# A change to a kernel

A Trainium2 kernel in Tile. Each change is traced through the code before it is run; then its result is given, and at the end why.

## The inputs

From the reference program:

~~~python
kernel_name = 'mk_conv_preact_d4_conv_nchw128_3db239'
~~~

The reference program's inputs, by name, type and shape:

~~~text
x: float32 [4, 128, 128, 128]
L0_conv_offset_w: float32 [27, 128, 3, 3]
L0_conv_offset_b: float32 [27]
L0_conv_weight: float32 [128, 128, 3, 3]
L1_conv_w3: float32 [16, 128, 5, 7]
L1_conv_w4: float32 [16, 16]
L1_conv_w5: float32 [128, 16]
L2_conv_pre_w: float32 [128]
L2_conv_pre_b: float32 [128]
L2_conv_post_w: float32 [128]
L2_conv_post_b: float32 [128]
L2_conv_dw_w: float32 [64, 1, 3, 3]
L2_conv_in_proj_w: float32 [256, 64]
L2_conv_conv_w: float32 [128, 1, 3, 3]
L2_conv_conv_b: float32 [128]
L2_conv_x_proj_w: float32 [4, 36, 128]
L2_conv_dt_w: float32 [4, 128, 4]
L2_conv_dt_b: float32 [4, 128]
L2_conv_A_logs: float32 [512, 16]
L2_conv_Ds: float32 [512]
L2_conv_out_norm_w: float32 [128]
L2_conv_out_norm_b: float32 [128]
L2_conv_out_proj_w: float32 [64, 128]
L3_conv_W: float32 [128, 128, 3, 3]
L3_conv_b: float32 [128]
~~~

## The kernel

This version passes the check below. Parts that the changes do not touch are left out, as marked.

~~~python
from contextlib import ExitStack
import numpy as np
import concourse.bass as bass
import concourse.tile as tile
from concourse import mybir
from concourse.masks import make_identity
from concourse._compat import with_exitstack
F32 = mybir.dt.float32
I32 = mybir.dt.int32
U32 = mybir.dt.uint32
AF = mybir.ActivationFunctionType
ALU = mybir.AluOpType
PSUM = bass.MemoryType.PSUM
DRAM = bass.MemoryType.DRAM
P = 128
H = 128
W = 128
HW = H * W
R = 4
N = R * W
NBLK = H // R
KK = 9
NST = 16
NDIR = 4
DTR = 4
HALF = P // 2
Q = 32
NG = 4
GN_EPS = 1e-5
PRE_EPS = 1e-6
OUT_EPS = 1e-5
MAX_OFF = max(H, W) / 4.0
THETA = 0.7
TW = W + 1
ROWS = 16
BPS = ROWS // R
SB = 8
BPB = SB // R
LOG_EXP = "natural_log_exp_and_others"
V_PREW, V_PREB, V_POSTW, V_POSTB, V_CONVB, V_ONW, V_ONB, V_B3 = range(8)
V_DTB = 8
V_DS = 12
NVEC = 16
def taps():
    order = [4] + [t for t in range(9) if t != 4]
    return [(t, t // 3 - 1, t % 3 - 1) for t in order]
def span(shift, n):
    lo, hi = max(0, -shift), n - max(0, shift)
    return slice(lo, hi), slice(lo + shift, hi + shift)
def row_span(y0, shift, top, rows=R):
    lo, hi = max(0, -(y0 + shift)), min(rows, H - (y0 + shift))
    if lo >= hi:
        return None
    return slice(lo, hi), slice(y0 + lo + shift - top, y0 + hi + shift - top)
def keep_order(tc, started):
    last = {}
    for ins in tc.nc.cur_bb.bb.instructions[started:]:
        before = last.get(ins.engine)
        if before is not None:
            tc.add_manual_dep(
                ins,
                before,
                mybir.DependencyInfo(mybir.DependencyClass.NoSync, mybir.DependencyReason.DATA),
                reason="in order",
            )
        last[ins.engine] = ins.name
MORE = None
def weave(n, order, ready=lambda t: True):
    total = n + max(step[0] for group in order for step in group if step is not MORE)
    for t in range(total):
# ... lines 71 to 78 left out
                    more = step[1](t - step[0])
                    left = left if more is None else more
            yield (t + (k + 1) / len(order)) / total
        for _ in left:
            pass
@with_exitstack
def conv_preact_kernel(ctx: ExitStack, tc: tile.TileContext, a: dict, nb: int):
    nc = tc.nc
    x_in, out = a["x"], a["out"]
    const = ctx.enter_context(tc.tile_pool(name="const", bufs=1))
    small = ctx.enter_context(tc.tile_pool(name="small", bufs=2))
    dram = ctx.enter_context(tc.tile_pool(name="dram", bufs=2, space=DRAM))
    hp = ctx.enter_context(tc.tile_pool(name="sch", bufs=4))
    bp = ctx.enter_context(tc.tile_pool(name="scb", bufs=2))
    sp = ctx.enter_context(tc.tile_pool(name="scp", bufs=2))
    pss = ctx.enter_context(tc.tile_pool(name="scps", bufs=1, space=PSUM))
    psb = ctx.enter_context(tc.tile_pool(name="bgps", bufs=1, space=PSUM))
    def load(pool, src, shape, name, **kw):
        t = pool.tile(shape, F32, name=name, **kw)
        nc.sync.dma_start(t, src)
        return t
    def bank(which, name):
        return psb.tile([P, N], F32, name=name, tag=f"bank{which}")
    waiting = []
    def store(dst, src, after=3, of=None):
        waiting.append([after, of, dst, src])
    def stored(of):
        return all(w[1] is not of for w in waiting)
    def tick():
        for w in waiting:
            w[0] -= 1
        while waiting and waiting[0][0] <= 0:
            nc.sync.dma_start(*waiting.pop(0)[2:])
    def flush():
        while waiting:
            nc.sync.dma_start(*waiting.pop(0)[2:])
    ident = const.tile([P, P], F32, name="ident")
    make_identity(nc, ident)
    started = len(tc.nc.cur_bb.bb.instructions)
    nc.scalar.preload_act_table_set(LOG_EXP)
    gmat = load(const, a["gmat"], [P, P], "gmat_sb")
    jmat = load(const, a["jmat"], [P, P], "jmat_sb")
    cmat = load(const, a["cmat"], [P, P], "cmat_sb")
    gather = load(const, a["gather"], [P, NG, P], "gather_sb")
    xbc = load(const, a["xbc"], [P, NDIR, P], "xbc_sb")
    vec = load(const, a["vec"], [P, NVEC], "vec_sb")
    def col(i):
        return vec[:, i : i + 1]
    def eps_col(value, name):
        t = const.tile([P, 1], F32, name=name)
        nc.vector.memset(t, value)
        return t
    gn_eps = eps_col(GN_EPS, "gn_eps")
    pre_eps = eps_col(PRE_EPS, "pre_eps")
    out_eps = eps_col(OUT_EPS, "out_eps")
    minus = eps_col(-1.0, "minus")
    zero = const.tile([P, 2 * P], F32, name="zero")
    nc.vector.memset(zero, 0.0)
    xdt = load(const, a["xdt"], [DTR, NDIR, P], "xdt_sb")
    dtt = load(const, a["dtt"], [DTR, NDIR, P], "dtt_sb")
    wd = const.tile([P, NDIR, P], F32, name="wd")
    for k in range(NDIR):
        pw = bank(0, "pwd")
        nc.tensor.matmul(pw[:, 0:P], xdt[:, k, :], dtt[:, k, :], start=True, stop=True)
        nc.scalar.copy(wd[:, k, :], pw[:, 0:P])
    neg_a = load(const, a["alog"], [P, NDIR, NST], "neg_a")
    nc.scalar.activation(neg_a, neg_a, AF.Exp)
    nc.vector.tensor_scalar_mul(neg_a, neg_a, -1.0)
    ds = const.tile([P, 1], F32, name="ds")
    nc.vector.reduce_sum(ds, vec[:, V_DS : V_DS + NDIR], axis=mybir.AxisListType.X)
    def blk(t, i):
        return t[:, i * N : (i + 1) * N]
    def rows_of(t, y, n):
        return t[:, y * W : (y + n) * W].rearrange("p (r w) -> p r w", w=W)
    def flat(t):
        return t.rearrange("p r w -> p (r w)")
    def rsqrt(dst, src, eps):
        nc.scalar.activation(dst, src, AF.Ln, bias=eps)
        nc.scalar.activation(dst, dst, AF.Exp, scale=-0.5)
    def gn_affine(stats):
        mv = small.tile([P, 2], F32, name="mv")
        nc.vector.bn_aggr(mv, stats)
        pm = bank(0, "pm")[:, 0:1]
        nc.tensor.matmul(pm, gmat, mv[:, 0:1], start=True, stop=True)
        d = small.tile([P, 1], F32, name="gnd")
        nc.vector.tensor_sub(d, mv[:, 0:1], pm)
        e = small.tile([P, 1], F32, name="gne")
        nc.vector.scalar_tensor_tensor(e, d, d, mv[:, 1:2], ALU.mult, ALU.add)
        pv = bank(1, "pv")[:, 0:1]
        nc.tensor.matmul(pv, gmat, e, start=True, stop=True)
        sc = small.tile([P, 1], F32, name="gnscale")
        rsqrt(sc, pv, gn_eps)
        sh = small.tile([P, 1], F32, name="gnshift")
        nc.vector.scalar_tensor_tensor(sh, pm, -1.0, sc, ALU.mult, ALU.mult)
        return sc, sh
    def new_stats(b, layer):
        return small.tile([P, NBLK, 6], F32, name=f"stats_{b}_{layer}", tag="stats", bufs=3)
    def image(name, parts=P):
        return dram.tile([parts, HW], F32, name=name)
    def layer0_table(st):
        xb = x_in[st["b"]].rearrange("c h w -> c (h w)")
        stats = new_stats(st["b"], 0)
        table = dram.tile([TW * TW, 4 * P], F32, name="table")
        tv = table.rearrange("(y x) (q c) -> y x q c", x=TW, q=4)
        xnd = image("xnd")
        with ExitStack() as s:
            lp = s.enter_context(tc.tile_pool(name="l0l", bufs=2))
            got = {}
            def fetch(j):
                got[j] = load(lp, xb[:, 2 * j * N : 2 * (j + 1) * N], [P, 2 * N], "xst", bufs=3)
            def measure(j):
                for i in range(2):
                    nc.vector.bn_stats(stats[:, 2 * j + i, :], blk(got[j], i))
            for f in weave(NBLK // 2, [[(0, fetch)], [(2, measure)]]):
                yield 0.25 * f
            sc, sh = gn_affine(stats)
            for y, q in ((0, 0), (H, 2)):
                dst = tv[y, :, q : q + 2, :].rearrange("x q c -> x (q c)")
                nc.sync.dma_start(dst[0:W], zero[0:W])
                nc.sync.dma_start(dst[W : W + 1], zero[0:1])
            for x, q, y in ((0, 0, 1), (W, 1, 1), (0, 2, 0), (W, 3, 0)):
                nc.sync.dma_start(tv[y : y + H, x, q, :], zero[:, 0:P])
            yield 0.25
            def fetch_block(i):
                got["x", i] = load(lp, blk(xb, i), [P, N], "xt", bufs=4)
            def normalise(i):
                got["n", i] = xn = lp.tile([P, N], F32, name="xn", bufs=3)
                nc.scalar.activation(xn, got["x", i], AF.Identity, bias=sh, scale=sc)
                store(blk(xnd, i), xn)
            def turn(i):
                got["t", i] = pt = bank(i % 2, "pt")
                for r in range(R):
                    nc.tensor.transpose(
                        pt[:, r * P : (r + 1) * P], got["n", i][:, r * W : (r + 1) * W], ident
                    )
            def put(i):
                y = i * R
                gt = lp.tile([P, R, P], F32, name="gt", bufs=4)
                nc.scalar.copy(gt, got["t", i])
                for q in range(4):
                    ty, tx = y + 1 - q // 2, 1 - q % 2
                    store(
                        tv[ty : ty + R, tx : tx + W, q, :].rearrange("y x c -> x y c"), gt
                    )
            for f in weave(NBLK, [[(4, put)], [(0, fetch_block), (2, normalise)], [(3, turn)]]):
                yield 0.25 + 0.75 * f
            flush()
        st["table"], st["xn"] = table, xnd
    def layer0(st):
# ... lines 228 to 230 left out
        with ExitStack() as s:
            wp = s.enter_context(tc.tile_pool(name="l0w", bufs=1))
            ow = load(wp, a["ow"], [P, KK, Q], "ow_sb")
            ob = load(wp, a["ob"].partition_broadcast(P), [P, Q], "ob_sb")
            w0 = load(wp, a["w0"], [P, KK, P], "w0_sb")
            xbase = load(wp, a["xbase"], [P, KK], "xbase_sb")
            gp = s.enter_context(tc.tile_pool(name="l0g", bufs=4))
            pp = s.enter_context(tc.tile_pool(name="l0p", bufs=2))
            mp = s.enter_context(tc.tile_pool(name="l0m", bufs=1))
            def floor_weights(pos, tag):
                shape = [P, ROWS * KK]
                whole = mp.tile(shape, I32, name=f"whole{tag}")
                nc.vector.tensor_copy(whole, pos)
                low = mp.tile(shape, F32, name=f"low{tag}")
                nc.vector.tensor_copy(low, whole)
                over = mp.tile(shape, F32, name=f"over{tag}")
# ... lines 247 to 249 left out
                frac = mp.tile(shape, F32, name=f"frac{tag}")
                nc.vector.tensor_sub(frac, pos, low)
                held = mp.tile(shape, F32, name=f"held{tag}")
# ... lines 253 to 259 left out
            def fetch_strip(j):
                y0 = j * ROWS
                top, end = max(0, y0 - 1), min(H, y0 + ROWS + 1)
                xs = pp.tile([P, ROWS + 2, W], F32, name="xs", bufs=1)
                nc.sync.dma_start(xs[:, 0 : end - top, :], rows_of(xnd, top, end - top))
                ybase = pp.tile([P, ROWS, KK], F32, name="ybase")
                nc.sync.dma_start(ybase, a["ybase"][y0 : y0 + ROWS].partition_broadcast(P))
                got["s", j] = xs, ybase, top
            def positions(j):
                y0 = j * ROWS
                xs, ybase, top = got["s", j]
                po = bank(3, "po")
                po3 = po.rearrange("p (r w) -> p r w", w=W)
                jobs = [[] for _ in range(BPS)]
# ... lines 274 to 285 left out
                pos_c = mp.tile([P, N], F32, name="pos_c")
                nc.scalar.copy(pos_c, po)
                yield
                pt = bank(3, "ptp")
                for r in range(R):
                    nc.tensor.transpose(pt[:, r * P : (r + 1) * P], pos_c[:, r * W : (r + 1) * W], ident)
                yield
                off = mp.tile([P, ROWS, Q], F32, name="off")
# ... lines 294 to 299 left out
                mask = mp.tile([P, ROWS, KK], F32, name="mask")
# ... lines 301 to 303 left out
                for axis in range(2):
                    pos = mp.tile([P, ROWS, KK], F32, name=f"pos{axis}")
# ... lines 306 to 320 left out
                idx = pp.tile([P, ROWS * KK], U32, name="idx")
                nc.vector.tensor_scalar(idx, hy, float(TW + 1), None, ALU.add)
                yield
                wt = pp.tile([P, 4, ROWS * KK], F32, name="wt")
# ... lines 325 to 327 left out
            def where(n):
                i, k = divmod(n, KK)
                return i, k, i // BPS, i % BPS
            def gather(n):
                i, k, j, q = where(n)
                if k == 0:
                    got["x", i] = load(pp, blk(xb, i), [P, N], "xres", bufs=3)
                idx = got["i", j][1]
                got["g", n] = g = gp.tile([P, R, 4, P], F32, name="g")
# ... lines 337 to 344 left out
            def weigh_low(c):
                def one(n):
                    i, k, j, q = where(n)
                    wv, g = got["i", j][0], got["g", n]
                    if c == 0:
                        got["w", n] = pw = bank(2, "pw0")
                    for r in range(R):
                        nc.scalar.activation(
                            pw[:, r * P : (r + 1) * P] if c == 0 else g[:, r, c, :],
                            g[:, r, c, :], AF.Copy, scale=wv[:, r, q, k, c : c + 1],
                        )
                return one
            def weigh(n):
                i, k, j, q = where(n)
                wv, g = got["i", j][0], got.pop(("g", n))
                pw = got.pop(("w", n)).rearrange("p (r c) -> p r c", r=R)
                for c in (1, 2):
                    nc.vector.tensor_add(pw, pw, g[:, :, c, :])
                got["v", n] = v = gp.tile([P, R, P], F32, name="v", bufs=2)
                for r in range(R):
                    nc.vector.scalar_tensor_tensor(
                        v[:, r, :], g[:, r, 3, :], wv[:, r, q, k, 3:4], pw[:, r, :], ALU.mult, ALU.add
                    )
            def turn(n):
                v = got.pop(("v", n))
                got["t", n] = pst = bank(1, "pst")
                for r in range(R):
                    nc.tensor.transpose(pst[:, r * P : (r + 1) * P], v[:, r, :], ident)
            def copy(n):
                got["c", n] = smp = pp.tile([P, N], F32, name="smp")
                nc.scalar.copy(smp, got.pop(("t", n)))
            def project(n):
                i, k, j, q = where(n)
                if k == 0:
                    got["a", i] = bank(0, "acc")
                nc.tensor.matmul(got["a", i], w0[:, k, :], got.pop(("c", n)), start=k == 0, stop=k == KK - 1)
            def add(n):
                i, k, j, q = where(n)
                if k < KK - 1:
                    return
                x1 = pp.tile([P, N], F32, name="x1")
                nc.vector.tensor_add(x1, got.pop(("a", i)), got.pop(("x", i)))
                nc.vector.bn_stats(stats_out[:, i, :], x1)
                store(blk(keep, i), x1)
            per, strips = BPS * KK, H // ROWS
            ahead = {}
            def look(n):
                j, m = divmod(n, per)
                if m == 0 and j + 1 < strips:
                    fetch_strip(j + 1)
                    ahead[j + 1] = positions(j + 1)
                if m > 1:
                    next(ahead.get(j + 1, iter(())), None)
                if m == per - 1:
                    for _ in ahead.get(j + 1, ()):
                        pass
# ... lines 401 to 410 left out
    def layer1(st):
        M = 7 * 16
        x1d, stats = st["x1"], st["stats1"]
        keep, stats_out = image("x2d"), new_stats(st["b"], 2)
        with ExitStack() as s:
            wp = s.enter_context(tc.tile_pool(name="l1w", bufs=1))
            pp = s.enter_context(tc.tile_pool(name="l1p", bufs=2))
# ... lines 418 to 422 left out
            w54 = wp.tile([M, P], F32, name="w54")
            nc.scalar.copy(w54, pw[0:M, 0:P])
            moved = []
            for n in range(2):
                t = wp.tile([M, SB, W], F32, name=f"moved{n}")
# ... lines 428 to 431 left out
            def strip(i):
                y0 = i // BPB * SB
                return max(0, y0 - 4), min(H, y0 + SB + 4)
            def fetch(i):
                if i % BPB == 0:
                    top, end = strip(i)
                    got["x", i // BPB] = xr = pp.tile([P, SB + 8, W], F32, name="xr")
                    nc.sync.dma_start(xr[:, 0 : end - top, :], rows_of(x1d, top, end - top))
            def normalise(i):
                j = i // BPB
                top, end = strip(i)
                if i % BPB == 0:
                    got["n", j] = pp.tile([P, SB + 8, W], F32, name="xn1", bufs=3)
                half = (end - top + 1) // 2
                o = slice(0, half) if i % BPB == 0 else slice(half, end - top)
                for y in range(o.start, o.stop, R):
                    sl = slice(y, min(y + R, o.stop))
                    nc.scalar.activation(
                        got["n", j][:, sl, :], got["x", j][:, sl, :], AF.Identity, bias=sh, scale=sc
                    )
            def rows_in(i):
                xn, top = got["n", i // BPB], strip(i)[0]
                got["p", i] = p1 = bank(i % 2 * 2, "p1")[0:M].rearrange("p (r w) -> p r w", w=W)
                use = [(ky, row_span(i * R, 2 * ky - 4, top)) for ky in (2, 0, 1, 3, 4)]
                use = [x for x in use if x[1] is not None]
                for n, (ky, (o, f)) in enumerate(use):
                    nc.tensor.matmul(
                        p1[:, o, :], w3[:, ky, :], xn[:, f, :], start=n == 0, stop=n == len(use) - 1
                    )
                    yield
            def copy(i):
                j, q = divmod(i, BPB)
                if q == 0:
                    got["t", j] = pp.tile([M, SB, W], F32, name="t")
                nc.scalar.copy(got["t", j][:, q * R : (q + 1) * R, :], got.pop(("p", i)))
            def move(i):
                j, q = divmod(i, BPB)
                if q == BPB - 1:
                    for kx in range(7):
                        o, f = span(3 * kx - 9, W)
                        part = slice(kx * 16, (kx + 1) * 16)
                        store(moved[j % 2][part, :, o], got["t", j][part, :, f])
            def fetch_block(i):
                got["r", i] = load(pp, blk(x1d, i), [P, N], "xr1", bufs=4)
            def columns_in(i):
                j, q = divmod(i, BPB)
                got["q", i] = p2 = bank(1, "p2")
                nc.tensor.matmul(
                    p2, w54, flat(moved[j % 2][:, q * R : (q + 1) * R, :]), start=True, stop=True
                )
            def add(i):
                x2 = pp.tile([P, N], F32, name="x2")
                nc.vector.tensor_add(x2, got.pop(("q", i)), got.pop(("r", i)))
                nc.vector.bn_stats(stats_out[:, i, :], x2)
                store(blk(keep, i), x2)
            order = [[(0, fetch), (5, copy)], [(4, rows_in), MORE], [MORE], [(9, add)], [MORE],
                     [(2, normalise), MORE], [MORE], [(8, columns_in)], [(5, move), (6, fetch_block)]]
            yield from weave(NBLK, order)
            flush()
        st["x2"], st["stats2"] = keep, stats_out
    def layer2_pre(st):
        CH = 32
        x2d, stats = st["x2"], st["stats2"]
        zd, yd = image("zd"), image("yd", HALF)
        urow, ucol = image("urow"), image("ucol")
        st["z"], st["y1"], st["u"], st["out"] = zd, yd, (urow, ucol), 0
        low = slice(0, HALF)
        with ExitStack() as s:
            wp = s.enter_context(tc.tile_pool(name="l2w", bufs=1))
            pp = s.enter_context(tc.tile_pool(name="l2p", bufs=2))
            inx = load(wp, a["inx"], [P, P], "inx_sb")
            inz = load(wp, a["inz"], [P, P], "inz_sb")
            eye2 = load(wp, a["eye2"], [P, HALF], "eye2_sb")
            convw = wp.tile([P, 6, P], F32, name="convw_sb")
            for h in range(2):
                nc.sync.dma_start(convw[h * HALF : (h + 1) * HALF], a["convw"][h].partition_broadcast(HALF))
            dww = load(wp, a["dww"], [P, 6], "dww_sb")
            yield 0.0
            diag = wp.tile([P, 6, HALF], F32, name="diag")
# ... lines 511 to 515 left out
            cms = wp.tile([P, P], F32, name="cms")
            nc.vector.tensor_scalar_mul(cms, cmat, sc)
            pb = bank(0, "pb0")[:, 0:1]
            nc.tensor.matmul(pb, cmat, sh, start=True, stop=True)
            shc = wp.tile([P, 1], F32, name="shc")
            nc.scalar.copy(shc, pb)
            yield 0.0
            got = {}
            def fetch(i):
                got["x", i] = load(pp, blk(x2d, i), [P, N], "xr2", bufs=3)
            def centre(i):
                got["d", i] = pd = bank(2, "pd2")
                nc.tensor.matmul(pd, cms, got.pop(("x", i)), start=True, stop=True)
            def square(i):
                pd = got.pop(("d", i))
                got["d", i] = d = pp.tile([P, N], F32, name="d2", bufs=3)
                nc.scalar.activation(d, pd, AF.Identity, bias=shc)
                got["s", i] = sq = pp.tile([P, N], F32, name="sq2", bufs=3)
                nc.scalar.activation(sq, pd, AF.Square, bias=shc)
            def spread_variance(i):
                got["v", i] = pv = bank(3, "pv2")
                nc.tensor.matmul(pv, jmat, got["s", i], start=True, stop=True)
            def invert(i):
                rsqrt(got["s", i], got.pop(("v", i)), pre_eps)
            def scale(i):
                d = got["d", i]
                nc.gpsimd.tensor_mul(d, d, got.pop(("s", i)))
            def window(i):
                if ("w", i) not in got:
                    got["w", i] = a, b = [
                        pp.tile([P, R + 2, W], F32, name=f"win{h}", bufs=4) for h in range(2)
                    ]
                    for edge, row in ((0, 0), (NBLK - 1, R + 1)):
                        if i == edge:
                            nc.gpsimd.memset(a[HALF:P, row, :], 0.0)
                            nc.gpsimd.memset(b[low, row, :], 0.0)
                return got["w", i]
            def affine(i):
# ... lines 554 to 559 left out
                for m, to, of in jobs:
                    for t, part in zip(window(m), (slice(HALF, P), low)):
                        nc.scalar.activation(
                            t[part, to, :], d[part, of, :], AF.Identity,
                            bias=vec[part, V_PREB : V_PREB + 1], scale=vec[part, V_PREW : V_PREW + 1],
                        )
            def shift(i):
                a, b = got["w", i]
                store(a[low, 1 : R + 2, :], a[HALF:P, 0 : R + 1, :], 2, a)
                store(b[HALF:P, 1 : R + 2, :], b[low, 0 : R + 1, :], 2, b)
            def convolve(i):
                a, b = got["w", i]
                if not (stored(a) and stored(b)):
                    flush()
                got["u", i] = px = bank(0, "px")
                got["y", i] = py = bank(1, "py")
                px3 = px.rearrange("p (r w) -> p r w", w=W)
                py3 = py[low].rearrange("p (r w) -> p r w", w=W)
# ... lines 578 to 586 left out
            def copy(i):
                j, q = divmod(i, BPB)
                if q == 0:
                    got["us", j] = pp.tile([P, SB, W], F32, name="u2")
                    got["zs", j] = pp.tile([P, SB, W], F32, name="z2")
                sl = slice(q * R, (q + 1) * R)
                nc.scalar.activation(
                    flat(got["us", j][:, sl, :]), got.pop(("u", i)), AF.Identity, bias=col(V_CONVB)
                )
                yt = pp.tile([HALF, N], F32, name="yt")
                nc.scalar.copy(yt, got.pop(("y", i))[low])
                store(blk(yd, i), yt)
            def gate(i):
                got["z", i] = pz = bank(2, "pz")
                nc.tensor.matmul(pz, inz, flat(got.pop(("w", i))[0][:, 1 : R + 1, :]), start=True, stop=True)
            def finish_strip(i):
                j, q = divmod(i, BPB)
                z = got["zs", j]
                nc.scalar.copy(flat(z[:, q * R : (q + 1) * R, :]), got.pop(("z", i)))
                if q < BPB - 1:
                    return
# ... lines 608 to 618 left out
                if y0 % CH == 0:
                    got["c"] = pp.tile([P, W, CH], F32, name="cols", bufs=1)
                o = y0 % CH
                nc.scalar.copy(got["c"][:, :, o : o + SB].rearrange("p w h -> p h w"), u)
                if (y0 + SB) % CH == 0:
                    c0 = y0 + SB - CH
                    store(
                        ucol.rearrange("p (w h) -> p w h", h=H)[:, :, c0 : c0 + CH], got["c"]
                    )
            order = [[(6, convolve), (0, fetch), (2, centre)], [MORE], [MORE], [MORE], [(2, square)],
                     [MORE], [MORE], [(3, spread_variance)], [MORE], [MORE], [(3, invert)], [MORE],
                     [MORE], [(4, affine), (5, shift)], [MORE], [MORE], [(3, scale)], [MORE], [],
                     [(6, copy)], [(6, gate)], [], [(6, finish_strip), MORE], [MORE], [MORE]]
            yield from weave(NBLK, order)
            flush()
        st["out"] = NBLK + 1
    def scan(st, pull):
        us = st["u"]
        st["y"] = ys = (image("yrow"), image("ycol"))
        seq = []
        for k in (0, 1, 3, 2):
# ... lines 640 to 644 left out
        def fetch(t):
            if t < len(seq):
                k, i, _, _ = seq[t]
                while st["out"] < (i + 1 if k == 0 else NBLK + 1):
                    pull()
                    tick()
                if not stored(us[0]):
                    flush()
                blocks[t]["u"] = load(sp, blk(us[k % 2], i), [P, N], "u", bufs=2)
        def prepare(t):
            k, i, back, second = seq[t]
            c = blocks[t]
            if k not in carries:
                carries[k] = small.tile([P, NST], F32, name="carry")
                nc.vector.memset(carries[k], 0.0)
            u = c["u"]
            pdt = pss.tile([P, N], F32, name="pdt", tag="dub")
            nc.tensor.matmul(pdt, wd[:, k, :], u, start=True, stop=True)
            yield
            dtb = col(V_DTB + k)
            e = sp.tile([P, N], F32, name="e", bufs=1)
            nc.scalar.activation(e, pdt, AF.Abs, bias=dtb)
            steps = sp.tile([P, 2, N], F32, name="steps")
            delta, du = steps[:, 0, :], steps[:, 1, :]
            nc.scalar.activation(delta, pdt, AF.Relu, bias=dtb)
            yield
            nc.scalar.activation(e, e, AF.Exp, scale=-1.0)
            yield
            one_e = sp.tile([P, N], F32, name="one_e", bufs=1)
            nc.scalar.activation(one_e, e, AF.Identity, bias=1.0)
            yield
            px = pss.tile([P, N], F32, name="pxbc", tag="dub")
            nc.tensor.matmul(px, xbc[:, k, :], u, start=True, stop=True)
            ln = sp.tile([P, N], F32, name="ln", bufs=1)
            nc.scalar.activation(ln, one_e, AF.Ln)
            yield
            nc.scalar.activation(one_e, one_e, AF.Identity, bias=minus)
            bc = sp.tile([2 * NST, N], F32, name="bc")
            nc.scalar.copy(bc, px[0 : 2 * NST])
            c["bc"] = bcd = dram.tile([2, NST, N], F32, name="bcd", bufs=4)
            store(bcd.rearrange("j s t -> (j s) t"), bc)
            yield
            nc.gpsimd.tensor_sub(e, e, one_e)
            yield
            nc.gpsimd.tensor_add(ln, ln, e)
            yield
            nc.gpsimd.tensor_add(delta, delta, ln)
            yield
            nc.gpsimd.tensor_mul(du, delta, u)
            c["steps"] = sd = dram.tile([P, 2 * N], F32, name="stepsd", bufs=4)
            store(sd, steps.rearrange("p j t -> p (j t)"))
        def spread_steps(t, g):
            blocks[t]["p", g] = p = sp.tile([P, 2, N], F32, name="spread", bufs=3)
            src = blocks[t]["steps"][g * Q : (g + 1) * Q]
            nc.sync.dma_start(
                p.rearrange("p j t -> p (j t)"), src.unsqueeze(1).to_broadcast([Q, P // Q, 2 * N])
            )
        def inputs_up(t, g):
            blocks[t]["pdu", g] = p = pss.tile([P, N], F32, name="dub", tag="dub")
            nc.scalar.copy(p, blocks[t]["p", g][:, 1, :])
        def spread_states(t, what):
            blocks[t][what] = p = bp.tile([P, NG, N], F32, name=what)
            src = blocks[t]["bc"][("bb", "cb").index(what)].rearrange("(s n) t -> s (n t)", n=NG)
            nc.sync.dma_start(
                p.rearrange("p n t -> p (n t)"), src.unsqueeze(0).to_broadcast([Q, P // Q, NG * N])
            )
        def decay(t, g, ng):
            k = seq[t][0]
            n = g * NG + ng
            pa = pss.tile([P, N], F32, name="pa", bufs=2)
            nc.scalar.activation(pa, blocks[t]["p", g][:, 0, :], AF.Exp, scale=neg_a[:, k, n : n + 1])
            blocks[t]["a", n] = pa
        def sums(t, g, half):
            c = blocks[t]
            k, i, back, second = seq[t]
            if g == 0 and half == 0:
                c["y"] = pss.tile([P, N], F32, name="yacc")
            for ng in (2 * half, 2 * half + 1):
                last = g == NG - 1 and ng == NG - 1
                nc.tensor.matmul(
                    c["y"], gather[:, g, :], c["h", g][:, ng, :],
                    start=g == 0 and ng == 0, stop=last and not second,
                )
            if last and second:
                nc.tensor.matmul(c["y"], ident, c["before"], start=False, stop=True)
        def finish(t):
            k, i, back, second = seq[t]
            y = sp.tile([P, N], F32, name="y")
            nc.scalar.copy(y, blocks[t]["y"])
            store(blk(ys[k % 2], i), y, of=ys)
            blocks[t] = None
            st["summed"] = t + 1 - 3 * NBLK
        def outputs(t, g, half):
            k, i, back, second = seq[t]
            h, cb = blocks[t]["h", g], blocks[t]["cb"]
            end = 0 if back else N - 1
            sl = slice(2 * half, 2 * half + 2)
            n = g * NG + 2 * half
            nc.scalar.copy(carries[k][:, n : n + 2].unsqueeze(2), h[:, sl, end : end + 1])
            nc.gpsimd.tensor_mul(h[:, sl, :], h[:, sl, :], cb[:, sl, :])
        for t in range(2):
            fetch(t)
        for t in range(2):
            for _ in prepare(t):
                pass
            fetch(t + 2)
        flush()
        for what in ("bb", "cb"):
            spread_states(0, what)
        for g in range(2):
            spread_steps(0, g)
        inputs_up(0, 0)
        decay(0, 0, 0)
        slots = len(seq) * NST
        for t, (k, i, back, second) in enumerate(seq):
            c = blocks[t]
            carry = carries[k]
            more = prepare(t + 2) if t + 2 < len(seq) else iter(())
            if t > 0:
                fetch(t + 3)
            for g in range(NG):
                then = (t, g + 1) if g + 1 < NG else (t + 1, 0)
                soon = (t, g + 2) if g + 2 < NG else (t + 1, g + 2 - NG)
                before = (t, g - 1) if g else (t - 1, NG - 1)
                c["h", g] = h = hp.tile([P, NG, N], F32, name="h")
                nc.vector.tensor_tensor(
                    h, c["pdu", g].unsqueeze(1).to_broadcast([P, NG, N]), c["bb"], ALU.mult
                )
                if before[0] >= 0:
                    outputs(*before, 1)
                if soon[0] < len(seq):
                    spread_steps(*soon)
                decay(t, g, 1)
                if g == 1:
                    if t + 1 < len(seq):
                        spread_states(t + 1, "bb")
                if g == 2 and t + 1 < len(seq):
                    spread_states(t + 1, "cb")
                if g == 3 and second:
                    c["before"] = load(sp, blk(ys[k % 2], i), [P, N], "before")
                for ng in range(NG):
                    n = g * NG + ng
                    if ng == 1:
                        decay(t, g, 2)
                        if g == 1 and t > 0:
                            finish(t - 1)
                    if ng == 2:
                        outputs(t, g, 0)
                        decay(t, g, 3)
                        if then[0] < len(seq):
                            inputs_up(*then)
                        if before[0] >= 0:
                            sums(*before, 0)
                    if ng == 3:
                        if before[0] >= 0:
                            sums(*before, 1)
                    o, f = h[:, ng, :], c["a", n]
                    if back:
# ... lines 803 to 805 left out
                        decay(*then, 0)
                    next(more, None)
                    yield (t * NST + n + 1) / slots
            for _ in more:
                pass
        t = len(seq) - 1
        outputs(t, NG - 1, 1)
        sums(t, 3, 0)
        sums(t, 3, 1)
        finish(t)
        flush()
    def layer2_post(st):
        CH = 16
        keep, stats_out = image("x3d"), new_stats(st["b"], 3)
        yrow, ycol = st["y"]
        urow = st["u"][0]
        with ExitStack() as s:
            wp = s.enter_context(tc.tile_pool(name="l2tw", bufs=1))
            lp = s.enter_context(tc.tile_pool(name="l2tl", bufs=3))
            pp = s.enter_context(tc.tile_pool(name="l2tp", bufs=2))
            outt = load(wp, a["outt"], [P, P], "outt_sb")
            event = load(wp, a["event"], [P, HALF], "event_sb")
            cmd = wp.tile([P, P], F32, name="cmd")
            nc.vector.tensor_scalar_mul(cmd, cmat, ds)
            po = bank(0, "po0")
            nc.tensor.matmul(po[:, 0:P], outt, cmat, start=True, stop=True)
            ow_w = wp.tile([P, P], F32, name="ow_w")
            nc.vector.tensor_scalar_mul(ow_w, po[:, 0:P], col(V_ONW))
            ow_b = wp.tile([P, P], F32, name="ow_b")
            nc.vector.tensor_scalar_mul(ow_b, po[:, 0:P], col(V_ONB))
            pe = bank(1, "pe0")
            nc.tensor.matmul(pe[0:HALF, 0:P], event, cmat, start=True, stop=True)
            evc = wp.tile([HALF, P], F32, name="evc")
            nc.scalar.copy(evc, pe[0:HALF, 0:P])
            got = {}
            def fetch(i):
                y = i * R // CH * CH
                if got.get("from") != y:
                    got["from"] = y
                    got["c"] = lp.tile([P, W, CH], F32, name="ycols", bufs=2)
                    nc.sync.dma_start(
                        got["c"], ycol.rearrange("p (w h) -> p w h", h=H)[:, :, y : y + CH]
                    )
                got["in", i] = (
                    got["c"],
                    load(lp, blk(yrow, i), [P, N], "yrl"),
                    load(lp, blk(urow, i), [P, N], "url"),
                )
            def fetch_gate(i):
                got["z", i] = load(lp, blk(st["z"], i), [P, N], "zl", bufs=5)
                got["y", i] = load(lp, blk(st["y1"], i), [HALF, N], "yl", bufs=5)
            def fetch_skip(i):
                got["x", i] = load(lp, blk(st["x2"], i), [P, N], "xl", bufs=4)
            def centre(i):
                cols, yr, ur = got.pop(("in", i))
                got["p", i] = pd = bank(0, "pd3")
                nc.tensor.matmul(pd, cmat, yr, start=True, stop=False)
                nc.tensor.matmul(pd, cmd, ur, start=False, stop=False)
                o = i * R % CH
                nc.tensor.matmul(
                    pd.rearrange("p (r w) -> p r w", w=W), cmat,
                    cols[:, :, o : o + R].rearrange("p w h -> p h w"), start=False, stop=True,
                )
            def square(i):
                p = got.pop(("p", i))
                got["d", i] = d = pp.tile([P, N], F32, name="d3", bufs=3)
                nc.scalar.copy(d, p)
                got["s", i] = sq = pp.tile([P, N], F32, name="sq3", bufs=3)
                nc.scalar.activation(sq, p, AF.Square)
            def spread_variance(i):
                got["v", i] = pv = bank(1, "pv3")
                nc.tensor.matmul(pv, jmat, got["s", i], start=True, stop=True)
            def invert(i):
                rsqrt(got["s", i], got.pop(("v", i)), out_eps)
            def gated(i):
                d = got["d", i]
                nc.gpsimd.tensor_mul(d, d, got.pop(("s", i)))
                nc.gpsimd.tensor_mul(d, d, got["z", i])
            def project(i):
                got["q", i] = pj = bank(2, "pj3")
                nc.tensor.matmul(pj, ow_w, got.pop(("d", i)), start=True, stop=False)
                nc.tensor.matmul(pj, ow_b, got.pop(("z", i)), start=False, stop=False)
                nc.tensor.matmul(pj, evc, got.pop(("y", i)), start=False, stop=True)
            def square_out(i):
                p = got.pop(("q", i))
                got["e", i] = d = pp.tile([P, N], F32, name="d4", bufs=4)
                nc.scalar.copy(d, p)
                got["t", i] = sq = pp.tile([P, N], F32, name="sq4", bufs=3)
                nc.scalar.activation(sq, p, AF.Square)
            def spread_out(i):
                got["w", i] = pv = bank(3, "pv4")
                nc.tensor.matmul(pv, jmat, got["t", i], start=True, stop=True)
            def invert_out(i):
                rsqrt(got["t", i], got.pop(("w", i)), pre_eps)
            def scale(i):
                d = got["e", i]
                nc.gpsimd.tensor_mul(d, d, got.pop(("t", i)))
            def affine(i):
                d = got["e", i]
                nc.scalar.activation(d, d, AF.Identity, bias=col(V_POSTB), scale=col(V_POSTW))
            def add(i):
                d = got.pop(("e", i))
                nc.gpsimd.tensor_add(d, d, got.pop(("x", i)))
                got["o", i] = d
            def measure(i):
                d = got.pop(("o", i))
                nc.vector.bn_stats(stats_out[:, i, :], d)
                store(blk(keep, i), d)
            def r(what):
                return lambda n: what(NBLK - 1 - n)
            def ready(n):
                return st["summed"] > min(n, NBLK - 1) and stored(st["y"])
# ... lines 918 to 921 left out
            yield from weave(NBLK, order, ready)
            flush()
        st["x3"], st["stats3"] = keep, stats_out
    def layer3(st):
        x3d, stats = st["x3"], st["stats3"]
        ob = out[st["b"]].rearrange("c h w -> c (h w)")
        with ExitStack() as s:
            wp = s.enter_context(tc.tile_pool(name="l3w", bufs=1))
            pp = s.enter_context(tc.tile_pool(name="l3p", bufs=2))
            w = load(wp, a["w_l3"], [P, KK, P], "w_l3_sb")
            for t in (1, 3, 5, 7):
                nc.vector.tensor_scalar_add(w[:, t, :], w[:, t, :], -THETA)
            nc.vector.tensor_scalar_add(w[:, 4, :], w[:, 4, :], 4.0 * THETA)
            edge = wp.tile([P, P], F32, name="edge")
# ... lines 936 to 938 left out
            def strip(i):
                y0 = i // BPB * SB
                return max(0, y0 - 1), min(H, y0 + SB + 1)
            def fetch(i):
                if i % BPB == 0:
                    top, end = strip(i)
                    got["x", i // BPB] = xr = pp.tile([P, SB + 2, W], F32, name="xr3", bufs=4)
                    nc.sync.dma_start(xr[:, 0 : end - top, :], rows_of(x3d, top, end - top))
            def normalise(i):
                j = i // BPB
                top, end = strip(i)
                if i % BPB == 0:
                    got["n", j] = pp.tile([P, SB + 2, W], F32, name="xn3", bufs=3)
                half = (end - top + 1) // 2
                o = slice(0, half) if i % BPB == 0 else slice(half, end - top)
                nc.scalar.activation(
                    got["n", j][:, o, :], got["x", j][:, o, :], AF.Identity, bias=sh, scale=sc
                )
            def convolve(i):
                y, top = i * R, strip(i)[0]
                xn = got["n", i // BPB]
                got["p", i] = p = bank(i % 3, "p3").rearrange("p (r w) -> p r w", w=W)
                jobs = []
                for t, ty, tx in taps():
# ... lines 963 to 975 left out
            def add(i):
                y, top = i * R, strip(i)[0]
                o = pp.tile([P, N], F32, name="o")
                at = slice(y - top, y - top + R)
                nc.vector.scalar_tensor_tensor(
                    o, flat(got.pop(("p", i))), col(V_B3), flat(got["x", i // BPB][:, at, :]), ALU.add, ALU.add
                )
                store(blk(ob, i), o)
            order = [[(0, fetch), (4, convolve), MORE], [MORE], [MORE], [MORE], [(5, add)], [MORE], [MORE],
                     [(2, normalise)], [MORE], [MORE], [MORE], [MORE], [MORE]]
            yield from weave(NBLK, order)
            flush()
    def chain(parts):
        total = sum(w for _, w in parts)
        done = 0.0
        for stage, w in parts:
            for f in stage:
                yield None if f is None else (done + w * f) / total
            done += w
    def rest(stage, when):
        first = 0.0
        while not when():
            first = next(stage)
            tick()
        return ((f - first) / (1.0 - first) for f in stage)
    def drain(gen):
        for _ in gen:
            tick()
    def together(main, side):
        at = 0.0
        def pull():
            nonlocal at
            f = next(side, 1.0)
            at = at if f is None else f
            return f is not None
        for f in main(pull):
            while at < f and pull():
                pass
            tick()
        drain(side)
    sts = [{"b": b} for b in range(nb)]
    last = nb - 1
    def head(b):
        return [(layer0_table(sts[b]), 12), (layer0(sts[b]), 28), (layer1(sts[b]), 14), (layer2_pre(sts[b]), 36)]
    def tail(b):
        return [(layer2_post(sts[b]), 16), (layer3(sts[b]), 22)]
    first = head(0)
    drain(chain(first[:3]))
    begun = rest(first[3][0], lambda: sts[0].get("out", 0) >= 10)
    for b in range(nb):
        side = [(begun, 18)] if b == 0 else tail(b - 1)
        if b < last:
            side += head(b + 1)
        else:
            side = [(stage, 2.5 * w) for stage, w in side] + [(layer2_post(sts[b]), 33)]
        together(lambda pull: scan(sts[b], pull), chain(side))
    drain(layer3(sts[last]))
    keep_order(tc, started)
def layouts(i):
    def c(v):
        return np.ascontiguousarray(v)
    def taps_first(w):
        o, ci, kh, kw = w.shape
        return c(w.transpose(1, 2, 3, 0).reshape(ci, kh * kw, o))
    def rows(v, top, shape):
        z = np.zeros(shape, v.dtype)
        z[top : top + v.shape[0]] = v
        return z
# ... lines 1044 to 1053 left out
    x["w4"] = c(np.tile(i["L1_conv_w4"], (1, 7)))
    x["w5"] = c(i["L1_conv_w5"].T)
    x["inx"] = c(np.tile(i["L2_conv_in_proj_w"][:P].T, (2, 1)))
    x["inz"] = rows(i["L2_conv_in_proj_w"][P:].T, HALF, (P, P))
    cw, dw = i["L2_conv_conv_w"].reshape(P, KK).T, i["L2_conv_dw_w"].reshape(HALF, KK)
    x["convw"] = c(np.stack([rows(cw[0:3], 0, (6, P)), cw[3:9]]))
    x["dww"] = c(np.concatenate([dw[:, 3:9], rows(dw[:, 0:3].T, 0, (6, HALF)).T], axis=0))
    xp = i["L2_conv_x_proj_w"]
    x["xdt"] = c(xp[:, :DTR].transpose(1, 0, 2))
    x["dtt"] = c(i["L2_conv_dt_w"].transpose(2, 0, 1))
    x["xbc"] = np.zeros((P, NDIR, P), f)
    x["xbc"][:, :, 0 : 2 * NST] = xp[:, DTR:].transpose(2, 0, 1)
    al = i["L2_conv_A_logs"].reshape(NDIR, NG, Q, P // Q, NG)
    x["alog"] = c(al.transpose(2, 3, 0, 1, 4).reshape(P, NDIR, NST))
    ow = np.zeros((P, P), f)
    ow[:, 1::2] = i["L2_conv_out_proj_w"].T
    x["outt"] = c(ow.T)
    x["w_l3"] = taps_first(i["L3_conv_W"])
    v = [i[n] for n in ("L2_conv_pre_w", "L2_conv_pre_b", "L2_conv_post_w", "L2_conv_post_b", "L2_conv_conv_b",
                        "L2_conv_out_norm_w", "L2_conv_out_norm_b", "L3_conv_b")]
    x["vec"] = c(np.stack(v + list(i["L2_conv_dt_b"]) + list(i["L2_conv_Ds"].reshape(NDIR, P)), axis=1))
    x["gmat"] = np.kron(np.eye(P // 4, dtype=f), np.full((4, 4), 0.25, f))
    x["jmat"] = np.full((P, P), 1.0 / P, f)
    x["cmat"] = eye - x["jmat"]
    x["gather"] = np.zeros((P, NG, P), f)
    for g in range(NG):
        x["gather"][:, g, g * Q : (g + 1) * Q] = np.repeat(np.eye(Q, dtype=f), P // Q, axis=0)
    x["event"] = c((np.repeat(np.eye(HALF, dtype=f), 2, axis=1) * (np.arange(P) % 2 == 0).astype(f)).T)
    x["eye2"] = np.tile(np.eye(HALF, dtype=f), (2, 1))
    x["ybase"] = (np.arange(H)[:, None] - 1 + ka // 3).astype(f)
# ... lines 1084 to 1086 left out
def kernel(**inputs):
    import concourse.bacc as _bacc
    import concourse.tile as _tile
    from concourse import mybir as _mybir
    from concourse.bass_utils import run_bass_kernel_spmd as _run
    arrays = layouts({k: np.asarray(v) for k, v in inputs.items()})
    nc = _bacc.Bacc("TRN2", target_bir_lowering=False, num_devices=1)
    args, feed = {}, {}
    for name, v in arrays.items():
        feed[f"in_{name}_dram"] = v
        args[name] = nc.dram_tensor(f"in_{name}_dram", v.shape, _mybir.dt.from_np(v.dtype), kind="ExternalInput").ap()
    args["out"] = nc.dram_tensor("out_0_dram", arrays["x"].shape, F32, kind="ExternalOutput").ap()
    with _tile.TileContext(nc) as tc:
        conv_preact_kernel(tc, args, arrays["x"].shape[0])
    r = _run(nc, [feed], core_ids=[0])
    return r.results[0]["out_0_dram"]
~~~

## The check

Each version is built for the chip and then run in the instruction-level simulator with its race detector on. The run must end, and the outputs must be finite and agree with the reference within bounds. A version can fail by a data race, a semaphore race, a deadlock, NaN or inf, wrong values, a read of memory that it has not written, or a refusal by the build. The simulator fills memory that was never written with NaN and refuses most reads of bytes that still belong to an earlier tile. Tile gives a tile its slot at its first write; tiles of one tag take their slots in the order in which the code first writes them, while other ready work may be reordered; a deadlock over slots is found when the kernel is built.

## Change 1, to the kernel above

~~~diff
--- before.py
+++ after.py
@@ -88,9 +88,6 @@
     const = ctx.enter_context(tc.tile_pool(name="const", bufs=1))
     small = ctx.enter_context(tc.tile_pool(name="small", bufs=2))
     dram = ctx.enter_context(tc.tile_pool(name="dram", bufs=2, space=DRAM))
-    hp = ctx.enter_context(tc.tile_pool(name="sch", bufs=4))
-    bp = ctx.enter_context(tc.tile_pool(name="scb", bufs=2))
-    sp = ctx.enter_context(tc.tile_pool(name="scp", bufs=2))
     pss = ctx.enter_context(tc.tile_pool(name="scps", bufs=1, space=PSUM))
     psb = ctx.enter_context(tc.tile_pool(name="bgps", bufs=1, space=PSUM))
     def load(pool, src, shape, name, **kw):
@@ -134,13 +131,17 @@
     minus = eps_col(-1.0, "minus")
     zero = const.tile([P, 2 * P], F32, name="zero")
     nc.vector.memset(zero, 0.0)
-    xdt = load(const, a["xdt"], [DTR, NDIR, P], "xdt_sb")
-    dtt = load(const, a["dtt"], [DTR, NDIR, P], "dtt_sb")
     wd = const.tile([P, NDIR, P], F32, name="wd")
-    for k in range(NDIR):
-        pw = bank(0, "pwd")
-        nc.tensor.matmul(pw[:, 0:P], xdt[:, k, :], dtt[:, k, :], start=True, stop=True)
-        nc.scalar.copy(wd[:, k, :], pw[:, 0:P])
+    with tc.tile_pool(name="steps", bufs=1) as wp:
+        xdt = load(wp, a["xdt"], [DTR, NDIR, P], "xdt_sb")
+        dtt = load(wp, a["dtt"], [DTR, NDIR, P], "dtt_sb")
+        for k in range(NDIR):
+            pw = bank(0, "pwd")
+            nc.tensor.matmul(pw[:, 0:P], xdt[:, k, :], dtt[:, k, :], start=True, stop=True)
+            nc.scalar.copy(wd[:, k, :], pw[:, 0:P])
+    hp = ctx.enter_context(tc.tile_pool(name="sch", bufs=4))
+    bp = ctx.enter_context(tc.tile_pool(name="scb", bufs=2))
+    sp = ctx.enter_context(tc.tile_pool(name="scp", bufs=2))
     neg_a = load(const, a["alog"], [P, NDIR, NST], "neg_a")
     nc.scalar.activation(neg_a, neg_a, AF.Exp)
     nc.vector.tensor_scalar_mul(neg_a, neg_a, -1.0)
@@ -664,7 +665,7 @@
             dtb = col(V_DTB + k)
             e = sp.tile([P, N], F32, name="e", bufs=1)
             nc.scalar.activation(e, pdt, AF.Abs, bias=dtb)
-            steps = sp.tile([P, 2, N], F32, name="steps")
+            steps = sp.tile([P, 2, N], F32, name="steps", bufs=1)
             delta, du = steps[:, 0, :], steps[:, 1, :]
             nc.scalar.activation(delta, pdt, AF.Relu, bias=dtb)
             yield
@@ -679,7 +680,7 @@
             nc.scalar.activation(ln, one_e, AF.Ln)
             yield
             nc.scalar.activation(one_e, one_e, AF.Identity, bias=minus)
-            bc = sp.tile([2 * NST, N], F32, name="bc")
+            bc = sp.tile([2 * NST, N], F32, name="bc", bufs=1)
             nc.scalar.copy(bc, px[0 : 2 * NST])
             c["bc"] = bcd = dram.tile([2, NST, N], F32, name="bcd", bufs=4)
             store(bcd.rearrange("j s t -> (j s) t"), bc)
@@ -729,7 +730,7 @@
                 nc.tensor.matmul(c["y"], ident, c["before"], start=False, stop=True)
         def finish(t):
             k, i, back, second = seq[t]
-            y = sp.tile([P, N], F32, name="y")
+            y = sp.tile([P, N], F32, name="y", bufs=1)
             nc.scalar.copy(y, blocks[t]["y"])
             store(blk(ys[k % 2], i), y, of=ys)
             blocks[t] = None
@@ -747,6 +748,7 @@
         for t in range(2):
             for _ in prepare(t):
                 pass
+            flush()
             fetch(t + 2)
         flush()
         for what in ("bb", "cb"):
@@ -781,7 +783,7 @@
                 if g == 2 and t + 1 < len(seq):
                     spread_states(t + 1, "cb")
                 if g == 3 and second:
-                    c["before"] = load(sp, blk(ys[k % 2], i), [P, N], "before")
+                    c["before"] = load(sp, blk(ys[k % 2], i), [P, N], "before", bufs=1)
                 for ng in range(NG):
                     n = g * NG + ng
                     if ng == 1:
@@ -815,7 +817,7 @@
         finish(t)
         flush()
     def layer2_post(st):
-        CH = 16
+        CH = 32
         keep, stats_out = image("x3d"), new_stats(st["b"], 3)
         yrow, ycol = st["y"]
         urow = st["u"][0]
@@ -852,10 +854,10 @@
                     load(lp, blk(urow, i), [P, N], "url"),
                 )
             def fetch_gate(i):
-                got["z", i] = load(lp, blk(st["z"], i), [P, N], "zl", bufs=5)
-                got["y", i] = load(lp, blk(st["y1"], i), [HALF, N], "yl", bufs=5)
+                got["z", i] = load(lp, blk(st["z"], i), [P, N], "zl", bufs=4)
+                got["y", i] = load(lp, blk(st["y1"], i), [HALF, N], "yl", bufs=4)
             def fetch_skip(i):
-                got["x", i] = load(lp, blk(st["x2"], i), [P, N], "xl", bufs=4)
+                got["x", i] = load(lp, blk(st["x2"], i), [P, N], "xl", bufs=3)
             def centre(i):
                 cols, yr, ur = got.pop(("in", i))
                 got["p", i] = pd = bank(0, "pd3")
@@ -1016,9 +1018,9 @@
     sts = [{"b": b} for b in range(nb)]
     last = nb - 1
     def head(b):
-        return [(layer0_table(sts[b]), 12), (layer0(sts[b]), 28), (layer1(sts[b]), 14), (layer2_pre(sts[b]), 36)]
+        return [(layer0_table(sts[b]), 11), (layer0(sts[b]), 27), (layer1(sts[b]), 13), (layer2_pre(sts[b]), 33)]
     def tail(b):
-        return [(layer2_post(sts[b]), 16), (layer3(sts[b]), 22)]
+        return [(layer2_post(sts[b]), 20), (layer3(sts[b]), 24)]
     first = head(0)
     drain(chain(first[:3]))
     begun = rest(first[3][0], lambda: sts[0].get("out", 0) >= 10)
@@ -1027,7 +1029,7 @@
         if b < last:
             side += head(b + 1)
         else:
-            side = [(stage, 2.5 * w) for stage, w in side] + [(layer2_post(sts[b]), 33)]
+            side = [(stage, 2.2 * w) for stage, w in side] + [(layer2_post(sts[b]), 33)]
         together(lambda pull: scan(sts[b], pull), chain(side))
     drain(layer3(sts[last]))
     keep_order(tc, started)
~~~

### Trace

1. Hunks in order.
 - Pools `sch`, `scb`, `scp` open later. `xdt`/`dtt` move from `const` to a new pool `steps`, closed after four matmuls.
 - In `prepare`, `steps` and `bc` go from 2 slots to 1. In `finish`, `y` goes to 1.
 - A `flush()` is added between `prepare(t)` and `fetch(t + 2)` in the scan preamble.
 - `before` goes to 1 slot.
 - `layer2_post` has CH 16→32, so `ycols` is [128,128,32]. `zl` and `yl` go 5→4, `xl` 4→3.
 - Pacing weights change in `head`, `tail` and the last `side`.

2. Does the short-lived pool lose `xdt` before use? The writers are the two loads into `wp` tiles. The readers are the four `nc.tensor.matmul(pw[:, 0:P], xdt[:, k, :], dtt[:, k, :], ...)`, all inside the `with`. The result `wd` is in `const`, written there by `nc.scalar.copy(wd[:, k, :], ...)`, and it outlives the pool. Pools opened next may take the same bytes, and their tiles then wait for the matmuls through tracked dependencies. The matmul waits on nothing later than itself: its inputs are the two loads and bank 0. The nesting is a proper stack, since `hp`, `bp` and `sp` open only after `wp` closes. `neg_a` joining `const` afterwards is no new situation, because const tiles were already made after later pools opened. Closed by the `with` block's extent.

3. `steps` with one slot, preamble. `prepare(0)` runs to its end and queues `store(sd, steps...)` in `waiting`; no DMA exists yet. `prepare(1)` then writes the single slot with `nc.scalar.activation(delta, pdt, AF.Relu, ...)`. Would that write have to wait on a DMA issued after it? The new `flush()` follows `for _ in prepare(t): pass`, so both stores of block 0 (`bc` and `steps`) enter the sync queue before `fetch(2)` and before `prepare(1)`. Every wait points backward in program order. After `prepare(1)` the same flush runs again, before `prepare(2)`.

4. `steps` and `bc` in the loop. `more = prepare(t + 2)`, with one `next` per slot, 16 slots per block. By count of yields: `pdt` at slot 0, the Relu write of `steps` at slot 1, the `bc` copy and its store at slot 5, and the last multiply and its `store(sd, ...)` at slot 9. `together` ticks once per scan yield and `store` has after=3, so that store is issued by the tick of slot 11. FIFO holding does not delay it, because every entry ahead is older and has at most 3. The next Relu write is slot 1 of block t+1, well behind. For `bc`, the store is issued around slot 7 and the next copy comes at slot 5 of the next block. The first trip (t=0 building block 2), a middle trip (t=60) and the last (t=125 building 127) are alike. For t=126 and 127 `more` is empty. The next image starts after the scan's closing `flush()`.

5. `y` with one slot. `finish(t - 1)` runs at g=1, ng=1, which is slot 5. Its store leaves by slot 7, and the next write is slot 5 of the following block. Last: `finish(126)` is at slot 5 of block 127, and `finish(127)` comes after the loop, eleven slots later, so the store already stands ahead. The final `flush()` sends block 127's.

6. `before` with one slot. It is loaded at g=3 (before slot 12) when `second`, and read by `nc.tensor.matmul(c["y"], ident, c["before"], ...)` in `sums(t, 3, 1)`, at g=0, ng=3 of block t+1 (slot 3). The next load is at slot 12 of block t+1, so the read precedes it in program order. For block 64, the load at slot 12 could read the just-finished end of pass 1. That row's store comes from `finish(63)` at slot 5 and is issued by slot 7, ahead of the load. The last reader, `sums(127,3,1)`, follows the loop. Closed by those positions.

7. Does the early `flush()` send data not yet written? `store` records a source after the producing instruction was emitted, so the dependency is seen when the DMA is issued. Side-stage entries sent sooner, such as `shift`, have their sources written in the lines before. No harm follows.

8. CH=32 in `layer2_post`. `y = i * R // CH * CH`: i=31 gives 96, i=24 gives 96, i=23 gives 64, i=0 gives 0. The offset `o = i * R % CH` gives 28 for 31, 0 for 24 and 28 for 23. The slice `[o : o + R]` ends at 32 at most, inside the tile. Each tuple `got["in", i]` keeps its own `cols`, and two slots cover a change of group every eight blocks. Is `ycol` complete over 32 rows? Its final writer is pass k=3, blocks 64–95, and `ready` demands `st["summed"] > min(n, NBLK - 1)`, meaning a finished block of pass 2 plus `stored(st["y"])`. The wider read therefore needs no new condition. DMA runs are 32 elements: 16384 runs over 16 engines is 1024 each, far below the 65,535 that the Trainium skill gives as the limit.

9. Space per partition. `ycols` adds 2×8 KiB = 16 KiB. `zl`, `yl` and `xl` give back 6 KiB. Globally `steps` gives 4, `bc`, `y` and `before` 2 each, and `xdt`/`dtt` 4, so 14 KiB. During `layer2_post` the net is −4 KiB; other stages gain 14 KiB. Closed by this sum: no peak grows against the version that built.

10. `zl`/`yl` at 4, `xl` at 3. `fetch_gate(i)` fills and `project(i)` reads last; `fetch_skip(i)` fills and `add(i)` reads last. The slot distance between them sits in the left-out `order` lines, partly unseen. If a load of block n+4 preceded `project(n)` with scan loads between, sync could block a load that TensorE needs. The printed lines show no such distance, so nothing is concluded.

11. Weights. The last side becomes 44×2.2 = 96.8 of about 129.8, so `layer2_post` starts near 0.746, against 95/128 = 0.742 before. Reads remain held by `ready`, and `pull` returns False on None, so pacing alters no data.

12. Weighing. Every single-slot tile has its store or last read emitted before its next write, and space shrinks. The riskiest new access is the Relu write to the single `steps` slot in `prepare(1)`, closed by the added `flush()`. What remains is the unseen distance for `zl` and `xl`, a possible deadlock only. The forecast is that the version will pass.

Verdict before the run: it passes the check (chance of passing: 83 in 100).

### Result

The version passed the check. It also gave the right result on a Trainium2 chip.

## Why change 1 passed

A near version deadlocked:

~~~text
DeadlockException: Deadlock detected!
Tile pxbc_14986 (needed by I-14987, InstMatmult from kernel.py::678) is waiting for a slot of tag 'dub' of pool 'scps' (bufs=1); all of that tag's slots are held by pdt_14977.
Tile steps_14981 (needed by I-14982, InstActivation from kernel.py::670) is waiting for a slot of tag 'steps' (without tag= or offset=, a tile's tag is its name) of pool 'scp' (bufs=1); all of that tag's slots are held by steps_14957.
Tile u_14999 (needed by I-15000, InstDMACopy from kernel.py::95) is waiting for a slot of tag 'u' (without tag= or offset=, a tile's tag is its name) of pool 'scp' (bufs=2); all of that tag's slots are held by u_14949, u_14975.
[cut]
~~~

From that version to this one:

~~~diff
--- before.py
+++ after.py
@@ -749,4 +749,5 @@
             for _ in prepare(t):
                 pass
+            flush()
             fetch(t + 2)
         flush()
~~~

The place most easily broken is the scan preamble with one `steps` slot. `prepare(0)` only queues `store(sd, steps...)` in `waiting`. The store becomes a DMA when `tick` or `flush` issues it. `prepare(1)` then writes the same slot with `nc.scalar.activation(delta, pdt, AF.Relu, bias=dtb)`. The slot is free only after that DMA, so the DMA must stand ahead of everything that waits for `prepare(1)`. The added `flush()` before `fetch(t + 2)` puts it there.

The near version lacks only that line, and its message names the tiles that wait; the order of the store and the load on the sync queue comes from the code. `steps_14981` waits for `steps_14957`. `u_14999`, likely the load of `fetch(3)`, waits for a slot held by `u_14949` and `u_14975`. The first of these is likely block 1's input, still needed by the stalled `prepare(1)`. Without the line, block 0's `steps` store is issued by the flush after the loop, behind that load on the sync queue. `keep_order` fixes each engine's program order, so the store cannot pass the load. `pxbc_14986` waiting on `pdt_14977` is likely the same stall, because the Relu still has to read `pdt`.

The deciding rule, from the code and the message: with one slot, and the program order fixed by `keep_order`, the reader that frees it must be issued before any load on the same queue that waits for its next writer. In the loop the ticks do this: the `steps` store queued at slot 9 leaves at slot 11, before the next Relu at slot 1.

The trace in hindsight. Step 3 decided it: it asked whether the Relu write would wait on a DMA issued later and closed that with the added `flush()`. The near run confirms the question was real. Step 10 rested on the left-out `order` lines of `layer2_post`; the pass settles its deadlock doubt for `zl`, `yl` and `xl` in the built program. Step 6 takes the fields of `seq` from left-out lines.

To carry over. When a tile whose store is deferred is cut to one slot, check at start-up, as well as in the steady loop, that the store is issued before any load on the same queue that waits for the tile's next writer.
